# A change to a kernel

A Trainium2 kernel in raw Bass. Each change is traced through the code before it is run; then its result is given, and at the end why.

## The inputs

The reference program's inputs, by name, type and shape:

~~~text
x: float32 [8, 256, 128]
ctx_1024: float32 [8, 256, 128]
L0_attn_W_qkv: float32 [384, 128]
L0_attn_b_qkv: float32 [384]
L0_attn_W_out: float32 [128, 128]
L0_attn_b_out: float32 [128]
L0_xattn_Wq: float32 [128, 128]
L0_xattn_bq: float32 [128]
L0_xattn_Wk: float32 [128, 128]
L0_xattn_bk: float32 [128]
L0_xattn_Wv: float32 [128, 128]
L0_xattn_bv: float32 [128]
L0_ffn_scores: float32 [512, 8]
L0_ffn_expert_weights: float32 [512, 2]
L0_ffn_top_experts: int32 [512, 2]
L0_ffn_w1: float32 [128, 1024]
L0_ffn_w2: float32 [1024, 128]
L1_attn_W_qkv: float32 [384, 128]
L1_attn_b_qkv: float32 [384]
L1_xattn_Wq: float32 [128, 128]
L1_xattn_bq: float32 [128]
L1_xattn_Wk: float32 [128, 128]
L1_xattn_bk: float32 [128]
L1_xattn_Wv: float32 [128, 128]
L1_xattn_bv: float32 [128]
L1_xattn_Wo: float32 [128, 128]
L1_xattn_bo: float32 [128]
L1_ffn_routing_token: float32 [128]
L1_ffn_gamma_l: float32 [128]
L1_ffn_w1_l: float32 [64, 128]
L1_ffn_b1_l: float32 [64]
L1_ffn_w2_l: float32 [128, 64]
L1_ffn_b2_l: float32 [128]
L1_ffn_gamma_h: float32 [128]
L1_ffn_w1_h: float32 [512, 128]
L1_ffn_b1_h: float32 [512]
L1_ffn_w2_h: float32 [128, 512]
L1_ffn_b2_h: float32 [128]
~~~

## The kernel

This version passes the check below. Parts that the changes do not touch are left out, as marked.

~~~python
import concourse.bass as bass
from concourse import mybir
from contextlib import ExitStack
import numpy as np
fp32 = mybir.dt.float32
bf16 = mybir.dt.bfloat16
int32 = mybir.dt.int32
ALU = mybir.AluOpType
ACT = mybir.ActivationFunctionType
AX = mybir.AxisListType
B, S, D = 8, 256, 128
P = 128
NT = S // P
H, DH = 16, 8
HP = H // 2
# ... lines 16 to 21 left out
NG = H // G
EPS = 1e-5
L = 4
FT = 4
NF = 8
# ... lines 27 to 42 stand in the diff
def build(nc, t):
    ctx = ExitStack()
    with ctx:
        def sb(name, shape, dt=fp32):
            return ctx.enter_context(nc.sbuf_tensor(name + "_sb", shape, dt))
        def ps(name, shape, dt=fp32):
            return ctx.enter_context(nc.psum_tensor(name, shape, dt))
        def sem(name):
            return ctx.enter_context(nc.semaphore(name))
        x_all = sb("x_all", [P, B * NT, D])
        ctxT = sb("ctxT", [P, B * S])
        ident = sb("ident", [P, P])
        ident_bf = sb("ident_bf", [P, P], bf16)
        minus_half = sb("minus_half", [P, FT])
# ... lines 57 to 77 left out
        den_inv = sb("den_inv", [P, H, 2])
# ... lines 79 to 95 left out
        f_hT = probT[:, :, :, :].rearrange("p h t q -> p (h t q)").rearrange("p (f q) -> p f q", f=NF)
        f_w1 = sb("f_w1", [P, NF, P])
        f_w2 = sb("f_w2", [P, NF, D])
# ... lines 99 to 111 stand in the diff
        d_b1 = sb("d_b1", [P, NC])
# ... lines 113 to 123 stand in the diff
        s_row = row()
        shifted = row()
        e_row = row()
        k_inv = sb("k_inv", [B, S])
        min_junk = row()
# ... lines 129 to 133 left out
        at_one = row()
        n_at_one = sb("n_at_one", [B, 1])
        place = row()
# ... lines 137 to 144 stand in the diff
        s2_ps = [ps(f"s2_ps{i}", [P, NT, S]) for i in range(2)]
        pv_ps = [ps("pv_ps", [P, 2, S]), s1_ps[2]]
        prep_ps = ps("prep_ps", [P, 2, S])
        out_ps = ps("out_ps", [P, 512])
        prep_bf = prep_ps[:, :, :].bitcast(bf16)
        x_in = [sem(f"x_in{i}") for i in range(4)]
        w_in, w_cross_in, w_rest_in, b_rest_in = sem("w_in"), sem("w_cross_in"), sem("w_rest_in"), sem("b_rest_in")
        ctx_in = [sem(f"ctx_in{i}") for i in range(2)]
        kv_psum, kv_copied, v_ctx_ready = sem("kv_psum"), sem("kv_copied"), sem("v_ctx_ready")
        ones_ready, stack_clear = sem("ones_ready"), sem("stack_clear")
        filled = [sem(f"filled{i}") for i in range(3)]
        v_aug_ready, pool_const = sem("v_aug_ready"), sem("pool_const")
        stats_ready, mv_ready, rstd_step, rstd_ready, xn_ready = (
            sem("stats_ready"), sem("mv_ready"), sem("rstd_step"), sem("rstd_ready"), sem("xn_ready"))
        xnT_psum, xnT_ready, qk_psum, qk_ready = sem("xnT_psum"), sem("xnT_ready"), sem("qk_psum"), sem("qk_ready")
        part1_ready, rest_ready, parts_ready = sem("part1_ready"), sem("rest_ready"), sem("parts_ready")
        v_psum, v_ready = sem("v_psum"), sem("v_ready")
        bv_ready, fold_psum, bias_folded = sem("bv_ready"), sem("fold_psum"), sem("bias_folded")
        stacked, first_keys = [sem(f"stacked{i}") for i in range(3)], sem("first_keys")
        s1_psum, max_ready, maxT_psum, maxT_ready = sem("s1_psum"), sem("max_ready"), sem("maxT_psum"), sem("maxT_ready")
        max_in = [[sem(f"max_in{i}{hf}") for hf in range(2)] for i in range(3)]
        s2_psum, exp_ready, pv_psum, uT_ready = sem("s2_psum"), sem("exp_ready"), sem("pv_psum"), sem("uT_ready")
        u_psum, inv_ready, o_ready = sem("u_psum"), sem("inv_ready"), sem("o_ready")
        oT_psum, oT_ready, y_psum = sem("oT_psum"), sem("oT_ready"), sem("y_psum")
        biased, x_ready = sem("biased"), sem("x_ready")
        causal_step = sem("causal_step")
        sc_psum, mask_step, negmax1_ready, bias_ready, prob_ready = (
            sem("sc_psum"), sem("mask_step"), sem("negmax1_ready"), sem("bias_ready"), sem("prob_ready"))
        probT_psum, probT_ready, o1_psum, inv1_ready, x_mid = (
            sem("probT_psum"), sem("probT_ready"), sem("o1_psum"), sem("inv1_ready"), sem("x_mid"))
        f_in, f_stats_ready, f_mv_ready, f_rstd_ready, f_xn_ready = (
# ... lines 176 to 187 stand in the diff
            sem("weight_ready"), sem("w_psum"), sem("w_ready"), sem("x_final"))
        out_done = [sem(f"out_done{i}") for i in range(4)]
# ... lines 190 to 203 left out
        def v_count(n):
            return n + 1 if n < B else max(B, n + 1 - B)
# ... lines 206 to 208 left out
            return [n for n in (i + d, i + d + 1) if n - i == d + (n >= 3 * B) and in_middle(n)]
        FFN_STEP = B + 5
# ... lines 211 to 217 stand in the diff
            return n % B if n < 2 * B else (n + FT // NT) % B
        def tiles(n):
            return slice(NT * batch(n), NT * batch(n) + NT)
        def last_tiles(b):
            return tiles(3 * B + b)
# ... lines 223 to 229 left out
        def up_bank(c):
            return (s1_ps if c < NC else s2_ps)[c % 2][:, :, :].rearrange("p t q -> p (t q)")
        def heavy_bank(b):
            return s1_ps[b % 2][:, 0, :].rearrange("p (t d) -> p t d", d=D)
        def light_bank(b):
            return (prep_ps, out_ps2)[b % 2][:, 0, :].rearrange("p (t d) -> p t d", d=D)
        def split(eng, m):
# ... lines 237 to 244 left out
            eng.tensor_tensor(rest[:, :, :], qkf[:, u], parts[:, u, :, 0, :], ALU.subtract).then_inc(rest_ready, 1)
            eng.tensor_tensor(parts[:, u, :, 1, :], qkf[:, u], parts[:, u, :, 0, :], ALU.subtract).then_inc(rest_ready, 1)
            eng.wait_ge(rest_ready, 2 * n + 2)
            eng.tensor_tensor(parts[:, u, :, 2, :], rest[:, :, :], parts[:, u, :, 1, :], ALU.subtract).then_inc(parts_ready, 1)
            eng.wait_ge(parts_ready, n + 1)
        @block.sync
        def _(sp):
            def load_x(c):
                tiles = slice(4 * c, 4 * c + 4)
                sp.dma_start(x_all[:, tiles, :], t["x"].rearrange("b (t p) d -> p (b t) d", p=P)[:, tiles, :]).then_inc(x_in[c], 16)
# ... lines 255 to 301 left out
            for c in range(4):
                sp.wait_ge(x_final, 4 * c + 4)
                two = slice(last_tiles(2 * c).start, last_tiles(2 * c + 1).stop)
                sp.dma_start(t["out"].rearrange("b (t p) d -> p (b t) d", p=P)[:, two, :], x_all[:, two, :]).then_inc(out_done[c], 16)
# ... lines 306 to 308 left out
        def _(pool):
            pool.memset(ident[:, :], 0.0).then_inc(pool_const, 1)
            pool.memset(minus_half[:, :], -0.5).then_inc(pool_const, 1)
            pool.wait_ge(pool_const, 2)
            pool.affine_select(out=ident[:, :], in_=ident[:, :], compare_op=ALU.not_equal, fill=1.0, base=0,
                               pattern=[[-1, P]], channel_multiplier=1).then_inc(pool_const, 1)
            pool.wait_ge(pool_const, 3)
            pool.tensor_copy(ident_bf[:, :], ident[:, :]).then_inc(pool_const, 1)
            pool.memset(causal[:, :], 0.0).then_inc(causal_step, 1)
            pool.wait_ge(causal_step, 1)
            pool.affine_select(out=causal[:, :], in_=causal[:, :], compare_op=ALU.is_ge, fill=-1e30, base=0,
                               pattern=[[-1, P]], channel_multiplier=1).then_inc(causal_step, 1)
# ... lines 321 to 323 left out
            def rstd_step_(n):
# ... lines 325 to 328 left out
                pool.tensor_tensor(rstd[:, u, :], rstd[:, u, :], minus_half[:, 0:NT], ALU.pow).then_inc(rstd_ready, 1)
            def add_bias(m):
# ... lines 331 to 334 left out
                x2 = x_all[:, tiles(n), :]
                pool.tensor_tensor(x2, x2, b_vo[:, l, 1:2, :].broadcast_to([P, NT, D]), ALU.add).then_inc(biased, 1)
# ... lines 337 to 340 left out
            def v_ctx_bias(b):
                if b == 0:
# ... lines 343 to 367 stand in the diff
                pool.wait_ge(f_rstd_ready, 1)
# ... lines 369 to 374 stand in the diff
                            f_rstd_step()
                for n in range(lo, lo + B):
# ... lines 377 to 382 left out
                    elif 2 <= n < B or n >= B + AHEAD_C:
                        rstd_step_(item(n))
# ... lines 385 to 390 stand in the diff
                        v_ctx_bias(2 * (n - 3))
# ... lines 392 to 397 stand in the diff
                pool.tensor_tensor(h2, h2, d_b2[:, 0:1, :].broadcast_to([P, NT, D]), ALU.add).then_inc(heavy_ready, 1)
        @block.scalar
        def _(act):
            def exps(n, h):
                c = H * n + h
                act.wait_ge(s2_psum, c + 1)
                if c >= 8:
                    act.wait_ge(pv_psum, c // G - 1)
                act.activation(probT[:, c % 8], s2_ps[c % 2][:, :, :], ACT.Exp, scale=DH ** -0.5).then_inc(exp_ready, 1)
            def xnT_copy(n):
                bank = pv_ps[0] if in_middle(n) else prep_ps
                act.wait_ge(xnT_psum, n + 1)
                if n >= 2:
                    if (n - 2) // B == 1:
                        act.wait_ge(qk_psum, n - 1)
                    else:
                        act.wait_ge(v_psum, v_count(n - 2))
# ... lines 415 to 441 left out
            def u_copy(n):
                act.wait_ge(pv_psum, NG * n + NG)
                if n >= 2:
                    act.wait_ge(u_psum, n - 1)
                act.activation(uT[:, n % 2], pv_ps[0][:, :, :], ACT.Copy).then_inc(uT_ready, 1)
# ... lines 447 to 460 left out
            def xrT_copy(b):
                act.wait_ge(xrT_psum, b + 1)
                act.activation(xrT[:, S * b:S * b + S], prep_ps[:, 0, :], ACT.Copy).then_inc(xrT_ready, 1)
            def hidden(q, f):
                c = NC * q + f
                act.wait_ge(d_h_psum, c + 1)
                if q >= 2:
                    act.wait_ge(d_y_psum, 4 * (q - 1))
                act.activation(d_hT[:, q % 2, f, :], up_bank(c), ACT.Gelu, bias=d_b1[:, f:f + 1]).then_inc(d_h_ready, 1)
            def oT_copy(n):
                act.wait_ge(oT_psum, n + 1)
                if n >= 2:
                    act.wait_ge(y_psum, n - 1)
                act.activation(oT[:, n % 2, :], out_ps[:, 0:S], ACT.Copy).then_inc(oT_ready, 1)
# ... lines 475 to 505 left out
            for lo in MANY:
                if lo == B:
                    for i in range(B, 3 * B + 1):
# ... lines 509 to 520 left out
                        else:
                            if B <= i - 1 < 3 * B:
                                probT_copy(i - 1)
                            if i == B:
                                u_copy(B - 1)
# ... lines 526 to 528 left out
                                softmax_exps(i)
                            for n in ahead(i, 2):
# ... lines 531 to 549 stand in the diff
                            max_copy(i, 1)
                        if h == 4 and has(i, lo):
# ... lines 552 to 554 left out
                        for _ in range(KV_AT.get(i, ()).count(h)):
# ... lines 556 to 565 left out
                        if h == 11 and has(i - 1, lo):
                            oT_copy(i - 1)
                        if h == 15 and x is not None and has(i + 3, lo):
                            v_copy(i + 3)
                        if h == 0 and lo == B and has(i - 3, lo):
                            xrT_copy(i - 3 - B)
            def shift_exp(j):
                act.wait_ge(shifted_ready, j + 1)
                act.activation(e_row[:, :], shifted[:, :], ACT.Exp).then_inc(e_ready, 1)
            def branch_copies(q):
                for b in (2 * q, 2 * q + 1):
                    act.wait_ge(d_y_psum, 2 * b + 1)
# ... lines 578 to 594 stand in the diff
            dve.memset(one_rows[:, :], 1.0).then_inc(ones_ready, 1)
            def prepare_v_aug(slots, count):
# ... lines 597 to 600 left out
            def ln_stats(n):
# ... lines 602 to 604 left out
                if l == 1:
                    dve.wait_ge(x_ready, n - B + 1)
# ... lines 607 to 612 left out
                for k in range(NT):
                    dve.bn_stats(stats[:, u, k, :], x_all[:, tiles(n).start + k, :]).then_inc(stats_ready, 1)
# ... lines 615 to 627 left out
            def v_copy_ahead(m):
                n = item(m)
                dve.wait_ge(v_psum, v_count(n))
# ... lines 631 to 645 left out
            def normalise(n):
                u = n % 2
                dve.wait_ge(u_psum, n + 1)
                if n >= 2:
                    dve.wait_ge(oT_psum, n - 1)
                strips = out_ps[:, :].rearrange("p (j e) -> p j e", e=32)
                dve.reciprocal(den_inv[:, :, :], strips[:, :, DH:2 * UW:UW]).then_inc(inv_ready, 1)
                dve.wait_ge(inv_ready, n + 1)
                dve.tensor_tensor(o_tok[:, u].rearrange("p t (j s d) -> p (t j) s d", s=2, d=DH),
                                  strips[:, :, 0:2 * UW].rearrange("p j (s e) -> p j s e", e=UW)[:, :, :, 0:DH],
                                  den_inv[:, :, :].unsqueeze(3).broadcast_to([P, H, 2, DH]), ALU.mult).then_inc(o_ready, 1)
            def residual(n):
                dve.wait_ge(y_psum, n + 1)
                dve.wait_ge(biased, n + 1)
                x2 = x_all[:, tiles(item(n)), :]
                dve.tensor_tensor(x2, out_ps[:, 0:S].rearrange("p (t d) -> p t d", d=D), x2, ALU.add).then_inc(x_ready, 1)
# ... lines 662 to 669 left out
            def softmax_bias(n):
# ... lines 671 to 688 left out
                dve.tensor_scalar(negbias[:, r % 2, :], negbias_raw[:, r % 2, :], D ** -0.5, None,
                                  ALU.mult).then_inc(bias_ready, 1)
# ... lines 691 to 701 left out
            def f_norm_stats():
                dve.wait_ge(x_mid, FT // NT)
                for k in range(FT):
                    dve.bn_stats(f_stats[:, k, :], x_all[:, k, :]).then_inc(f_stats_ready, 1)
# ... lines 706 to 708 left out
            def f_apply():
                dve.wait_ge(f_rstd_ready, 2)
                for k in range(FT):
                    dve.tensor_scalar(f_xn[:, k, :], x_all[:, k, :], f_mv[:, k, 0:1], f_rstd[:, k:k + 1],
                                      ALU.subtract, ALU.mult).then_inc(f_xn_ready, 1)
                dve.wait_ge(f_in, 48)
                dve.tensor_tensor(f_wsum[:, :], f_ew[:, :, 0], f_ew[:, :, 1], ALU.add).then_inc(f_wsum_ready, 1)
            def f_residual(k):
# ... lines 717 to 719 left out
                dve.scalar_tensor_tensor(out=x_all[:, k, :], in0=out_ps[:, S:S + D], scalar=f_wsum[:, k:k + 1],
                                         in1=x_all[:, k, :], op0=ALU.mult, op1=ALU.add).then_inc(f_x, 1)
            def z_norm_stats(b):
                dve.wait_ge(x_ready, B + b + 1)
                for k in range(NT):
                    dve.bn_stats(z_stats[:, b % 2, k, :], x_all[:, last_tiles(b).start + k, :]).then_inc(z_stats_ready, 1)
# ... lines 726 to 753 stand in the diff
                dve.tensor_scalar(d_w1[:, NC - 1, :], d_w1[:, NC - 1, :], gamma[:, 1:2], D ** 0.5, ALU.mult, ALU.mult).then_inc(d_folded, 1)
                dve.memset(ones[:, :], 1.0).then_inc(s_row_ready, 1)
                dve.memset(k_inv[:, :], 1.0 / KEFF).then_inc(s_row_ready, 1)
                dve.memset(level[:, 0:1], S / KEFF * float(np.exp(LEVEL0))).then_inc(chain, 1)
            for lo in MANY:
                if lo == B:
                    fold_gamma()
                    for i in range(B, 3 * B + 1):
                        if i == B:
                            normalise(B - 1)
# ... lines 764 to 786 left out
                for i in steps_of(lo):
                    x = prepared(i, lo)
                    for h in range(H):
# ... lines 790 to 802 left out
                        if h == 4 and has(i - 1, lo):
                            normalise(i - 1)
# ... lines 805 to 811 left out
                        if h == 15 and has(i - 1, lo):
                            residual(i - 1)
                        if lo == B and has(i - 2, lo):
# ... lines 815 to 823 stand in the diff
            dve.tensor_reduce(shift[:, :], s_row[:, :], axis=AX.X, op=ALU.max).then_inc(s_row_ready, 1)
            dve.wait_ge(s_row_ready, 4)
            dve.tensor_scalar(shift[:, :], shift[:, :], 0.0, -LEVEL0, ALU.min, ALU.add).then_inc(s_row_ready, 1)
# ... lines 827 to 848 stand in the diff
                    dve.wait_ge(chain, steps + 2 * j + 1)
# ... lines 850 to 858 stand in the diff
                bits = level[:, a:a + 1].bitcast(int32)
                dve.wait_ge(chain, steps + 2 * j + 1)
                dve.tensor_scalar(exponent[:, :], bits, 23, None, ALU.logical_shift_right).then_inc(shift_step, 1)
                dve.tensor_scalar(bits, bits, 0x7FFFFF, 0x3F800000, ALU.bitwise_and, ALU.bitwise_or).then_inc(chain, 1)
                dve.wait_ge(shift_step, 3 * j + 1)
                dve.tensor_scalar(expo_f[:, :], exponent[:, :], LN2, -127 * LN2 - LEVEL0, ALU.mult, ALU.add).then_inc(shift_step, 1)
                dve.wait_ge(shift_step, 3 * j + 2)
                dve.tensor_tensor(shift[:, :], shift[:, :], expo_f[:, :], ALU.add).then_inc(shift_step, 1)
                dve.wait_ge(shift_step, 3 * j + 3)
# ... lines 868 to 876 stand in the diff
                                     op1=ALU.mult, accum_out=n_at_one[:, :]).then_inc(pick_step, 1)
            dve.reciprocal(inv_level[:, :], last_level).then_inc(score_step, 1)
            dve.wait_ge(pick_step, 2)
            dve.tensor_tensor_scan(out=place[:, :], data0=ones[:, :], data1=at_one[:, :], initial=0.0, op0=ALU.mult,
                                   op1=ALU.add).then_inc(pick_step, 1)
            dve.tensor_scalar(n_at_one[:, :], n_at_one[:, :], float(TOPK), None, ALU.is_le).then_inc(pick_step, 1)
            dve.wait_ge(score_step, 1)
            dve.tensor_scalar(score[:, :], e_row[:, :], inv_level[:, :], 1.0, ALU.mult, ALU.min).then_inc(score_step, 1)
            dve.wait_ge(pick_step, 4)
            dve.scalar_tensor_tensor(out=at_one[:, :], in0=place[:, :], scalar=float(TOPK), in1=at_one[:, :], op0=ALU.is_le,
                                     op1=ALU.mult).then_inc(pick_step, 1)
            dve.wait_ge(score_step, 2)
            dve.tensor_scalar(weight[:, :], score[:, :], -1.0, 1.0, ALU.mult, ALU.add).then_inc(score_step, 1)
            dve.wait_ge(pick_step, 5)
            dve.scalar_tensor_tensor(out=at_one[:, :], in0=highest[:, :], scalar=n_at_one[:, :], in1=at_one[:, :], op0=ALU.mult,
                                     op1=ALU.max).then_inc(pick_step, 1)
            dve.wait_ge(score_step, 3)
            dve.tensor_tensor(weight[:, :], weight[:, :], score[:, :], ALU.add).then_inc(score_step, 1)
            dve.wait_ge(pick_step, 6)
            dve.wait_ge(score_step, 4)
            dve.tensor_tensor(weight[:, :], at_one[:, :], weight[:, :], ALU.mult).then_inc(weight_ready, 1)
            dve.wait_ge(w_psum, 1)
            dve.tensor_copy(w_tok[:, :, :].rearrange("p t b -> p (t b)"), pv_ps[1][:, 0, 0:NT * B]).then_inc(w_ready, 1)
            dve.wait_ge(w_ready, 1)
            for b in range(B):
                for k in range(NT):
                    c = NT * b + k
                    if k == 0:
                        dve.wait_ge(heavy_ready, b + 1)
                        dve.wait_ge(light_done, b + 1)
                    x1 = x_all[:, last_tiles(b).start + k, :]
                    dve.scalar_tensor_tensor(out=x1, in0=heavy[:, c, :], scalar=w_tok[:, k, b:b + 1], in1=x1,
                                             op0=ALU.mult, op1=ALU.add).then_inc(x_final, 1)
        @block.tensor
        def _(pe):
# ... lines 912 to 943 left out
            def v_project(n):
                u, l = n % 2, n // B
                bank = pv_ps[1] if in_middle(n) else prep_ps
                for k in range(NT):
                    src = xnT[:, u, k * P:(k + 1) * P] if l in SELF else ctxT[:, S * batch(n) + k * P:S * batch(n) + (k + 1) * P]
# ... lines 949 to 993 left out
            def weighted_sum(n, g):
                pe.wait_ge(exp_ready, H * n + G * (g + 1))
                if g == 0:
                    pe.wait_ge(v_ready, v_count(item(n)))
                    if n >= 1:
                        pe.wait_ge(uT_ready, n)
                v_cols = v_aug[:, n % 4].rearrange("p t h e -> p t (h e)")
                for k in range(NT):
                    for q in range(G):
                        h, j = G * g + q, q ^ (g % 2)
                        first = 32 * h - UW * (q % 2)
                        i = pe.matmul(pv_ps[0][32 * j:32 * j + 32, g // 2, :], v_cols[:, k, first:first + 32], probT[:, h % 8, k, :],
                                      start=(g % 2 == 0 and k == 0), stop=(g % 2 == 1 and k == NT - 1))
                i.then_inc(pv_psum, 1)
            def u_transpose(n):
                pe.wait_ge(uT_ready, n + 1)
                if n >= 1:
                    pe.wait_ge(x_ready, n)
                for k in range(NT):
                    for hf in range(2):
                        c = (2 * k + hf) * P
                        i = pe.transpose(out_ps[:, c:c + P], uT[:, n % 2, hf, k * P:(k + 1) * P], ident[:, :])
                i.then_inc(u_psum, 1)
            def o_transpose(n):
                pe.wait_ge(o_ready, n + 1)
                for k in range(NT):
                    i = pe.transpose(out_ps[:, k * P:(k + 1) * P], o_tok[:, n % 2, k, :], ident[:, :])
                i.then_inc(oT_psum, 1)
            def xr_transpose(b):
                pe.wait_ge(xr_ready, b + 1)
                for k in range(NT):
                    i = pe.transpose(prep_ps[:, 0, k * P:(k + 1) * P], xr[:, b % 2, k, :], ident[:, :])
                i.then_inc(xrT_psum, 1)
            def out_project(n):
                pe.wait_ge(oT_ready, n + 1)
                for k in range(NT):
# ... lines 1030 to 1035 stand in the diff
                    if c >= 2:
                        pe.wait_ge(d_h_ready, c - 1)
                    pe.matmul(up_bank(c), d_w1[:, f, :], xrT[:, 2 * S * q:2 * S * (q + 1)],
                              start=True, stop=True).then_inc(d_h_psum, 1)
            def scores_one(n):
# ... lines 1041 to 1044 left out
                for k in range(NT):
                    w = P if n >= 2 * B and k == 0 else S
                    keys = k_ctx[:, S * batch(n):S * batch(n) + S] if n < 2 * B else qkf[:, u, 1, 0:w]
                    i = pe.matmul(s1_ps[r % 2][:, k, 0:w], qkf[:, u, 0, k * P:(k + 1) * P], keys, start=True, stop=True)
# ... lines 1049 to 1061 left out
            def weighted_sum_one(n):
# ... lines 1063 to 1066 left out
                else:
                    pe.wait_ge(v_ready, v_count(n))
# ... lines 1069 to 1100 left out
            for lo in MANY:
                if lo == B:
                    for i in range(B, 3 * B + 1):
# ... lines 1104 to 1129 left out
                        if i == B:
                            pe.wait_ge(exp_ready, H * B)
# ... lines 1132 to 1138 left out
                        for n in ahead(i, 1):
                            if n >= 2 * B:
                                pe.wait_ge(v_ready, v_count(n - 1))
# ... lines 1142 to 1146 left out
                        if i == B:
                            o_transpose(B - 1)
# ... lines 1149 to 1155 stand in the diff
                    x = prepared(i, lo)
                    if i == B:
                        pe.wait_ge(probT_ready, 2 * B)
                        pe.wait_ge(xnT_ready, 3 * B + AHEAD_C)
                        pe.wait_ge(v_ready, v_count(3 * B + AHEAD_C - 1))
                        pe.wait_ge(x_mid, 2 * B)
                    if x == B:
                        pe.wait_ge(w_rest_in, 16)
                    for h in range(H):
# ... lines 1165 to 1177 stand in the diff
                            if prep_free:
                                pe.wait_ge(*prep_free)
                            max_transpose(i, 1)
                            prep_free = (maxT_ready, 2 * i + 2)
                        if h == 3 and has(i - 1, lo):
                            u_transpose(i - 1)
# ... lines 1184 to 1188 left out
                        if h % G == 1 and h >= G and has(i, lo):
                            weighted_sum(i, h // G - 1)
# ... lines 1191 to 1199 left out
                        if h == 11 and has(i - 1, lo):
                            o_transpose(i - 1)
                        if h == 10 and has(i + 1, lo):
# ... lines 1203 to 1205 left out
                            prep_free = (maxT_ready, 2 * (i + 1) + 1)
                        for _ in range(KV_AT.get(i, ()).count(h)):
                            kv_project(kv_done)
                            kv_done += 1
                        if h == 14 and x is not None and x // B != 1:
# ... lines 1211 to 1213 left out
                            prep_free = (v_ready, v_count(x))
                        if h == 15 and has(i - 1, lo):
                            out_project(i - 1)
                        if h == 15 and lo == B and has(i - 2, lo) and i - 2 < lo + B - 1:
                            if prep_free:
# ... lines 1219 to 1237 stand in the diff
                    if b >= 2:
                        pe.wait_ge(light_done, b - 1)
                        pe.wait_ge(heavy_copied, b - 1)
                    toks = [slice((NT * e + k) * P, (NT * e + k + 1) * P) for k in range(NT)]
                    for k in range(NT):
                        for f in range(NC - 1):
# ... lines 1244 to 1269 stand in the diff
    perm = np.arange(D).reshape(HP, 2, DH).transpose(1, 2, 0).reshape(-1)
    o_order = np.array([[(4 * (2 * hf + ((j & 1) ^ s)) + (j ^ (j & 1) ^ s)) * DH + d for s in range(2) for d in range(DH)]
# ... lines 1272 to 1291 left out
    out["d_w1"] = np.concatenate([i["L1_ffn_w1_h"].T, pad(i["L1_ffn_w1_l"].T, 1)], 1).reshape(D, NC, P)
    out["d_w2"] = np.concatenate([i["L1_ffn_w2_h"].T, pad(i["L1_ffn_w2_l"].T, 0)], 0).reshape(NC, P, D).transpose(1, 0, 2)
# ... lines 1294 to 1308 left out
~~~

## The check

Each version is built for the chip and then run in the instruction-level simulator with its race detector on. The run must end, and the outputs must be finite and agree with the reference within bounds. A version can fail by a data race, a semaphore race, a deadlock, NaN or inf, wrong values, a read of memory that it has not written, or a refusal by the build. The simulator fills memory that was never written with NaN and refuses most reads of bytes that still belong to an earlier tile.

## Change 1, to the kernel above

~~~diff
--- before.py
+++ after.py
@@ -27,16 +27,15 @@
 NC = 5
 KEFF = 144.0
 TOPK = 128
-NEVER = -3e38
-TOP_HALVES_AHEAD = (3, 1)
+JUST_BELOW = -1e-37
+NEVER_ABOVE = 3e38
 BLOCKS = (25, 24)
 LEVEL0 = 62.0
-SHIFT_AT = (2, 4)
+RANKED = 5
 TOP = 80.0
 LN2 = float(np.log(2.0))
 KV_AT = {-2: (15, 15, 15), -1: (1, 4, 7, 10, 13)}
 FIRST = (0, 1, B)
-UP_AT = (2, 5, 8, 12, 14)
 AHEAD = 2
 AHEAD_C = 3
 SELF = (0, 2)
@@ -99,13 +98,17 @@
         f_ew = sb("f_ew", [P, FT, 2])
         f_wsum = sb("f_wsum", [P, FT])
         route = sb("route", [P, D])
+        s_raw = sb("s_raw", [P, B, NT])
         s_tok = sb("s_tok", [P, B, NT])
-        z = sb("z", [P, 2, NT, D])
+        rank_mask = sb("rank_mask", [P, NT, S])
+        rank_junk = sb("rank_junk", [P, S])
+        rank = sb("rank", [P, NT, B])
         z_stats = sb("z_stats", [P, 2, NT, 6])
         z_mv = sb("z_mv", [P, B, NT, 2])
         z_rstd = sb("z_rstd", [P, B, NT])
         s_junk = sb("s_junk", [P, D])
         rnorm = sb("rnorm", [P, B, NT])
+        xr_scale = sb("xr_scale", [P, B, NT])
         xr = sb("xr", [P, 2, NT, D])
         xrT = sb("xrT", [P, B * S])
         d_w1 = sb("d_w1", [P, NC, P])
@@ -113,11 +116,11 @@
         d_w2 = sb("d_w2", [P, NC, D])
         d_b2 = sb("d_b2", [P, 2, D])
         gamma = sb("gamma", [P, 2])
-        late = sb("late", [P, 8 * NC * P + 11 * S])
+        late = sb("late", [P, 8 * NC * P + 9 * S])
         stack_free = late[:, :]
         d_hT = stack_free[:, 0:8 * NC * P].rearrange("p (u f q) -> p u f q", u=2, f=NC)
         heavy = ctxT[:, :].rearrange("p (t d) -> p t d", d=D)
-        rows_free = iter(range(8 * NC * P, 8 * NC * P + 11 * S, S))
+        rows_free = iter(range(8 * NC * P, 8 * NC * P + 9 * S, S))
         def row():
             first = next(rows_free)
             return stack_free[0:B, first:first + S]
@@ -137,8 +140,6 @@
         highest = row()
         inv_level = sb("inv_level", [B, 1])
         score = row()
-        work = [row(), row()]
-        top8 = sb("top8", [B, 8])
         weight = row()
         w_tok = sb("w_tok", [P, NT, B])
         s1_ps = [ps(f"s1_ps{i}", [P, NT, S]) for i in range(3)]
@@ -176,12 +177,13 @@
             sem("f_in"), sem("f_stats_ready"), sem("f_mv_ready"), sem("f_rstd_ready"), sem("f_xn_ready"))
         f_xnT_psum, f_xnT_ready, f_h_psum, f_h_ready, f_y_psum, f_wsum_ready, f_x = (
             sem("f_xnT_psum"), sem("f_xnT_ready"), sem("f_h_psum"), sem("f_h_ready"), sem("f_y_psum"), sem("f_wsum_ready"), sem("f_x"))
-        d_in, d_folded, s_tok_ready, z_stats_ready, z_mv_ready, z_ready, rn_step, rn_ready = (
-            sem("d_in"), sem("d_folded"), sem("s_tok_ready"), sem("z_stats_ready"), sem("z_mv_ready"), sem("z_ready"), sem("rn_step"), sem("rn_ready"))
+        d_in, d_folded, s_tok_ready, z_stats_ready, z_mv_ready, s_raw_ready, rn_step, rn_ready = (
+            sem("d_in"), sem("d_folded"), sem("s_tok_ready"), sem("z_stats_ready"), sem("z_mv_ready"), sem("s_raw_ready"), sem("rn_step"), sem("rn_ready"))
+        mask_ready, others_psum, rank_ready, rank_psum = sem("mask_ready"), sem("others_psum"), sem("rank_ready"), sem("rank_psum")
         xr_ready, xrT_psum, xrT_ready, light_bias = sem("xr_ready"), sem("xrT_psum"), sem("xrT_ready"), sem("light_bias")
         d_h_psum, d_h_ready, d_y_psum, light_done, heavy_copied, heavy_ready = (
             sem("d_h_psum"), sem("d_h_ready"), sem("d_y_psum"), sem("light_done"), sem("heavy_copied"), sem("heavy_ready"))
-        shift_step, top_step, pick_step, score_step = sem("shift_step"), sem("top_step"), sem("pick_step"), sem("score_step")
+        shift_step, pick_step, score_step = sem("shift_step"), sem("pick_step"), sem("score_step")
         s_row_psum, s_row_ready, chain, shifted_ready, e_ready = (
             sem("s_row_psum"), sem("s_row_ready"), sem("chain"), sem("shifted_ready"), sem("e_ready"))
         weight_ready, w_psum, w_ready, x_final = (
@@ -211,7 +213,7 @@
         def at(lo, first, second):
             return second if lo else first
         def steps_of(lo):
-            return range(-3, B) if lo == 0 else range(B - 1, 2 * B + 2)
+            return range(-3, B) if lo == 0 else range(B - 1, 2 * B)
         def item(m):
             return m if m < B else m + 2 * B
         def batch(n):
@@ -343,25 +345,47 @@
                     pool.wait_ge(b_rest_in, 16)
                 pool.wait_ge(kv_copied, 2 * b + 2)
                 pool.tensor_tensor(v_ctx[:, b], v_ctx[:, b], b_vo[:, 1, 0:1, :].broadcast_to([P, NT, D]), ALU.add).then_inc(v_ctx_ready, 1)
+            def mask_of_ranks():
+                pool.memset(rank_mask[:, :, :], 0.0).then_inc(mask_ready, 1)
+                pool.wait_ge(mask_ready, 1)
+                for k in range(NT):
+                    pool.affine_select(out=rank_mask[:, k, :], in_=rank_mask[:, k, :], compare_op=ALU.is_ge, fill=JUST_BELOW,
+                                       base=-k * P, pattern=[[1, S]], channel_multiplier=-1).then_inc(mask_ready, 1)
+                    pool.wait_ge(mask_ready, 2 * k + 2)
+                    pool.affine_select(out=rank_mask[:, k, :], in_=rank_mask[:, k, :], compare_op=ALU.not_equal, fill=NEVER_ABOVE,
+                                       base=-k * P, pattern=[[1, S]], channel_multiplier=-1).then_inc(mask_ready, 1)
             def z_norms(b):
-                if b == 0:
-                    pool.wait_ge(d_in, 96)
                 pool.wait_ge(z_mv_ready, NT * (b + 1))
                 rs, rn, var = z_rstd[:, b, :], rnorm[:, b, :], z_mv[:, b, :, 1]
                 pool.tensor_scalar(rs, var, EPS, None, ALU.add).then_inc(rn_step, 1)
-                pool.wait_ge(rn_step, 5 * b + 1)
+                pool.wait_ge(rn_step, 6 * b + 1)
                 pool.tensor_tensor(rs, rs, minus_half[:, 0:NT], ALU.pow).then_inc(rn_step, 1)
-                pool.wait_ge(rn_step, 5 * b + 2)
+                pool.wait_ge(rn_step, 6 * b + 2)
+                pool.wait_ge(s_raw_ready, NT * (b + 1))
+                pool.tensor_tensor(s_tok[:, b, :], s_raw[:, b, :], rs, ALU.mult).then_inc(s_tok_ready, 1)
                 pool.tensor_tensor(rn, var, rs, ALU.mult).then_inc(rn_step, 1)
-                pool.wait_ge(rn_step, 5 * b + 3)
+                pool.wait_ge(rn_step, 6 * b + 3)
                 pool.tensor_tensor(rn, rn, rs, ALU.mult).then_inc(rn_step, 1)
-                pool.wait_ge(rn_step, 5 * b + 4)
+                pool.wait_ge(rn_step, 6 * b + 4)
                 pool.tensor_scalar(rn, rn, float(D), 1e-24, ALU.mult, ALU.max).then_inc(rn_step, 1)
-                pool.wait_ge(rn_step, 5 * b + 5)
-                pool.tensor_tensor(rn, rn, minus_half[:, 0:NT], ALU.pow).then_inc(rn_ready, 1)
-                pool.wait_ge(z_ready, b + 1)
+                pool.wait_ge(rn_step, 6 * b + 5)
+                pool.tensor_tensor(rn, rn, minus_half[:, 0:NT], ALU.pow).then_inc(rn_step, 1)
+                pool.wait_ge(rn_step, 6 * b + 6)
+                pool.tensor_tensor(xr_scale[:, b, :], rn, rs, ALU.mult).then_inc(rn_ready, 1)
+            def light_bias_(b):
+                if b == 0:
+                    pool.wait_ge(d_in, 96)
+                pool.wait_ge(xr_ready, b + 1)
                 x2 = x_all[:, last_tiles(b), :]
                 pool.tensor_tensor(x2, x2, d_b2[:, 1:2, :].broadcast_to([P, NT, D]), ALU.add).then_inc(light_bias, 1)
+            def xr_last():
+                b = B - 1
+                pool.wait_ge(rn_ready, B)
+                pool.wait_ge(xrT_psum, b - 1)
+                for k in range(NT):
+                    i = pool.tensor_scalar(xr[:, b % 2, k, :], x_all[:, last_tiles(b).start + k, :], z_mv[:, b, k, 0:1], xr_scale[:, b, k:k + 1],
+                                           ALU.subtract, ALU.mult)
+                i.then_inc(xr_ready, 1)
             def f_rstd_step():
                 pool.wait_ge(f_mv_ready, FT)
                 pool.tensor_scalar(f_rstd[:, :], f_mv[:, :, 1], EPS, None, ALU.add).then_inc(f_rstd_ready, 1)
@@ -369,6 +393,7 @@
                 pool.tensor_tensor(f_rstd[:, :], f_rstd[:, :], minus_half[:, :], ALU.pow).then_inc(f_rstd_ready, 1)
             for lo in MANY:
                 if lo == B:
+                    mask_of_ranks()
                     for n in range(B, 3 * B + AHEAD_C):
                         rstd_step_(n)
                         if n == B + 6:
@@ -385,6 +410,8 @@
                     add_bias(n)
                     if lo == B and n >= lo + 5:
                         z_norms(n - lo - 5)
+                    if lo == B and n >= lo + 6:
+                        light_bias_(n - lo - 6)
                     if n not in FIRST:
                         split(pool, n)
                     if lo == 0 and B // 2 > n - 3 >= 0:
@@ -392,6 +419,11 @@
                         v_ctx_bias(2 * (n - 3) + 1)
             for b in range(3, B):
                 z_norms(b)
+                if b < B - 1:
+                    light_bias_(b - 1)
+            xr_last()
+            light_bias_(B - 2)
+            light_bias_(B - 1)
             for b in range(B):
                 pool.wait_ge(heavy_copied, b + 1)
                 h2 = heavy[:, NT * b:NT * b + NT, :]
@@ -531,19 +563,12 @@
                                 xnT_copy(n)
                             if i == B:
                                 oT_copy(B - 1)
-                ups = 0
                 kv_done = 0 if lo == 0 else B
                 for i in steps_of(lo):
                     x = prepared(i, lo)
                     for h in range(H):
                         if has(i, lo):
                             exps(i, h)
-                        if i == 2 * B and h in UP_AT:
-                            if ups == 0:
-                                act.wait_ge(d_in, 96)
-                                act.wait_ge(s2_psum, 2 * H * B)
-                            hidden(0, ups)
-                            ups += 1
                         if h == 1 and has(i - 1, lo):
                             u_copy(i - 1)
                         if h == 3 and has(i, lo):
@@ -578,17 +603,26 @@
                     act.activation(heavy[:, NT * b:NT * b + NT, :], heavy_bank(b), ACT.Copy).then_inc(heavy_copied, 1)
                     act.wait_ge(d_y_psum, 2 * b + 2)
                     act.activation(x_all[:, last_tiles(b), :], light_bank(b), ACT.Copy).then_inc(light_done, 1)
-            for q in range(4):
-                for f in range(NC):
-                    if (q, f) == SHIFT_AT:
-                        shift_exp(1)
-                    if q >= 1:
-                        hidden(q, f)
-                if q == 0:
-                    xrT_copy(B - 1)
-                    shift_exp(0)
-                if q >= 1:
-                    branch_copies(q - 1)
+            def hiddens(q, chunks):
+                for f in chunks:
+                    hidden(q, f)
+            u_copy(2 * B - 1)
+            act.wait_ge(d_in, 96)
+            hiddens(0, (0, 1))
+            oT_copy(2 * B - 1)
+            xrT_copy(B - 3)
+            hiddens(0, (2, 3))
+            xrT_copy(B - 2)
+            hiddens(0, (4,))
+            hiddens(1, range(NC))
+            shift_exp(0)
+            branch_copies(0)
+            xrT_copy(B - 1)
+            hiddens(2, range(NC))
+            branch_copies(1)
+            shift_exp(1)
+            hiddens(3, range(NC))
+            branch_copies(2)
             branch_copies(3)
         @block.vector
         def _(dve):
@@ -726,28 +760,34 @@
                 for k in range(NT):
                     dve.wait_ge(z_stats_ready, NT * b + k + 1)
                     dve.bn_aggr(z_mv[:, b, k, :], z_stats[:, b % 2, k, :]).then_inc(z_mv_ready, 1)
-            def z_apply(b):
-                dve.wait_ge(rn_step, 5 * b + 2)
-                for k in range(NT):
-                    i = dve.tensor_scalar(z[:, b % 2, k, :], x_all[:, last_tiles(b).start + k, :], z_mv[:, b, k, 0:1], z_rstd[:, b, k:k + 1],
-                                          ALU.subtract, ALU.mult)
-                i.then_inc(z_ready, 1)
             def z_route(b):
                 if b == 0:
                     dve.wait_ge(d_in, 96)
-                dve.wait_ge(z_ready, b + 1)
+                dve.wait_ge(z_mv_ready, NT * (b + 1))
                 for k in range(NT):
                     c = NT * b + k
                     if c >= 1:
-                        dve.wait_ge(s_tok_ready, c)
-                    dve.scalar_tensor_tensor(out=s_junk[:, :], in0=z[:, b % 2, k, :], scalar=1.0, in1=route[:, :], op0=ALU.mult,
-                                             op1=ALU.mult, accum_out=s_tok[:, b, k:k + 1]).then_inc(s_tok_ready, 1)
+                        dve.wait_ge(s_raw_ready, c)
+                    dve.scalar_tensor_tensor(out=s_junk[:, :], in0=x_all[:, last_tiles(b).start + k, :], scalar=z_mv[:, b, k, 0:1], in1=route[:, :],
+                                             op0=ALU.subtract, op1=ALU.mult, accum_out=s_raw[:, b, k:k + 1]).then_inc(s_raw_ready, 1)
+            def xr_apply(b):
                 dve.wait_ge(rn_ready, b + 1)
                 if b >= 2:
                     dve.wait_ge(xrT_psum, b - 1)
                 for k in range(NT):
-                    i = dve.tensor_scalar(xr[:, b % 2, k, :], z[:, b % 2, k, :], rnorm[:, b, k:k + 1], None, ALU.mult)
+                    i = dve.tensor_scalar(xr[:, b % 2, k, :], x_all[:, last_tiles(b).start + k, :], z_mv[:, b, k, 0:1], xr_scale[:, b, k:k + 1],
+                                          ALU.subtract, ALU.mult)
                 i.then_inc(xr_ready, 1)
+            def ranks(b):
+                if b == 0:
+                    dve.wait_ge(mask_ready, 2 * NT + 1)
+                dve.wait_ge(others_psum, b + 1)
+                for k in range(NT):
+                    c = NT * b + k
+                    if c >= 1:
+                        dve.wait_ge(rank_ready, c)
+                    dve.scalar_tensor_tensor(out=rank_junk[:, :], in0=s1_ps[2][:, 0, :], scalar=s_tok[:, b, k:k + 1], in1=rank_mask[:, k, :],
+                                             op0=ALU.subtract, op1=ALU.is_gt, accum_out=rank[:, k, b:b + 1]).then_inc(rank_ready, 1)
             def fold_gamma():
                 dve.wait_ge(d_in, 96)
                 dve.tensor_scalar(d_w1[:, 0:NC - 1, :], d_w1[:, 0:NC - 1, :], gamma[:, 0:1], D ** 0.5, ALU.mult, ALU.mult).then_inc(d_folded, 1)
@@ -815,9 +855,20 @@
                             if h == 3:
                                 z_norm_stats(i - 2 - B)
                             if h == 7:
-                                z_apply(i - 2 - B)
-                            if h == 13:
                                 z_route(i - 2 - B)
+                            if h == 12:
+                                xr_apply(i - 2 - B)
+                        if i == 2 * B - 1 and h % 3 == 2:
+                            ranks(h // 3)
+            z_norm_stats(B - 2)
+            z_route(B - 2)
+            normalise(2 * B - 1)
+            ranks(RANKED)
+            xr_apply(B - 2)
+            residual(2 * B - 1)
+            z_norm_stats(B - 1)
+            z_route(B - 1)
+            ranks(B - 2)
             dve.wait_ge(s_row_psum, 1)
             dve.tensor_copy(s_row[:, :], pv_ps[0][0:B, 0, :]).then_inc(s_row_ready, 1)
             dve.wait_ge(s_row_ready, 3)
@@ -827,22 +878,10 @@
             dve.wait_ge(s_row_ready, 5)
             def reshift():
                 dve.tensor_scalar(shifted[:, :], s_row[:, :], shift[:, 0:1], TOP, ALU.subtract, ALU.min).then_inc(shifted_ready, 1)
-            def top_half(m):
-                r = m // 2
-                src = s_row[:, :] if r == 0 else work[(r - 1) % 2][:, :]
-                if m >= 1:
-                    dve.wait_ge(top_step, m)
-                if m % 2 == 0:
-                    dve.max(out=top8[:, :], in_=src).then_inc(top_step, 1)
-                else:
-                    dve.match_replace(out=work[r % 2][:, :], in_to_replace=top8[:, :], in_values=src,
-                                      imm_value=NEVER).then_inc(top_step, 1)
             reshift()
-            steps, halves = 0, 0
+            ranks(B - 1)
+            steps = 0
             for j, count in enumerate(BLOCKS):
-                for _ in range(TOP_HALVES_AHEAD[j]):
-                    top_half(halves)
-                    halves += 1
                 dve.wait_ge(e_ready, j + 1)
                 for k in range(count):
                     a = steps % 2
@@ -850,9 +889,6 @@
                     dve.scalar_tensor_tensor(out=min_junk[:, :], in0=e_row[:, :], scalar=level[:, a:a + 1], in1=k_inv[:, :],
                                              op0=ALU.min, op1=ALU.mult, accum_out=level[:, 1 - a:2 - a]).then_inc(chain, 1)
                     steps += 1
-                    if halves < 2 * (TOPK // 8) - sum(TOP_HALVES_AHEAD[j + 1:]):
-                        top_half(halves)
-                        halves += 1
                 a = steps % 2
                 if j == len(BLOCKS) - 1:
                     break
@@ -868,9 +904,8 @@
                 reshift()
                 dve.wait_ge(chain, steps + 2 * j + 2)
                 dve.tensor_scalar(level[:, a:a + 1], level[:, a:a + 1], float(np.exp(LEVEL0)), None, ALU.mult).then_inc(chain, 1)
-            dve.wait_ge(top_step, 2 * (TOPK // 8))
-            dve.tensor_scalar(highest[:, :], work[(TOPK // 8 - 1) % 2][:, :], NEVER, None, ALU.is_equal).then_inc(pick_step, 1)
-            assert halves == 2 * (TOPK // 8)
+            dve.wait_ge(rank_psum, 1)
+            dve.tensor_scalar(highest[:, :], s1_ps[2][0:B, 1, :], TOPK - 0.5, None, ALU.is_lt).then_inc(pick_step, 1)
             dve.wait_ge(chain, steps + 2 * (len(BLOCKS) - 1) + 1)
             last_level = level[:, steps % 2:steps % 2 + 1]
             dve.scalar_tensor_tensor(out=at_one[:, :], in0=e_row[:, :], scalar=last_level, in1=ones[:, :], op0=ALU.is_ge,
@@ -1030,6 +1065,20 @@
                     i = pe.matmul(out_ps[:, k * D:(k + 1) * D], oT[:, n % 2, k * P:(k + 1) * P], w_att[:, item(n) // B, 3, :],
                                   start=True, stop=True)
                 i.then_inc(y_psum, 1)
+            def spread_scores(b):
+                pe.wait_ge(s_tok_ready, b + 1)
+                if b == 0:
+                    pe.wait_ge(max_ready, 2 * H * B)
+                if b >= 1:
+                    pe.wait_ge(rank_ready, NT * b)
+                for k in range(NT):
+                    i = pe.transpose(s1_ps[2][:, 0, k * P:(k + 1) * P], s_tok[:, b, k:k + 1].broadcast_to([P, P]), ident[:, :])
+                i.then_inc(others_psum, 1)
+            def rank_transpose():
+                pe.wait_ge(rank_ready, NT * B)
+                for k in range(NT):
+                    i = pe.transpose(s1_ps[2][0:B, 1, k * P:(k + 1) * P], rank[:, k, :], ident[:, :])
+                i.then_inc(rank_psum, 1)
             def up(q, chunks=range(NC)):
                 for f in chunks:
                     c = NC * q + f
@@ -1149,7 +1198,6 @@
                             out_project(B - 1)
                     pe.wait_ge(prob_ready, NT * 2 * B)
                     pe.wait_ge(v_ready, v_count(3 * B + AHEAD_C - 1))
-                ups = 0
                 prep_free = (qk_ready, 2 * (3 * B + AHEAD_C)) if lo else None
                 kv_done = 0 if lo == 0 else B
                 for i in steps_of(lo):
@@ -1165,13 +1213,8 @@
                         if (i, h) == (0, 0):
                             pe.wait_ge(kv_copied, 2 * B)
                         both_scores(i, h, has(i, lo), has(i + 1, lo))
-                        if i == 2 * B and h in UP_AT:
-                            if ups == 0:
-                                pe.wait_ge(d_folded, 2)
-                                pe.wait_ge(xrT_ready, 2)
-                                pe.wait_ge(max_ready, 2 * H * B)
-                            up(0, [ups])
-                            ups += 1
+                        if i == 2 * B - 1 and h % 3 == 2:
+                            spread_scores(h // 3)
                         if h == 1 and has(i - 1, lo):
                             weighted_sum(i - 1, 3)
                         if h == 3 and has(i, lo):
@@ -1219,19 +1262,12 @@
                                 pe.wait_ge(*prep_free)
                             xr_transpose(i - 2 - B)
                             prep_free = (xrT_ready, i - 2 - B + 1)
-            pe.wait_ge(x_ready, 2 * B)
-            pe.wait_ge(v_ready, v_count(4 * B - 1))
-            pe.wait_ge(maxT_ready, 4 * B)
-            pe.wait_ge(max_ready, 2 * H * B)
-            pe.wait_ge(exp_ready, 2 * H * B)
-            pe.wait_ge(uT_ready, 2 * B)
             def weight_transpose():
                 pe.wait_ge(weight_ready, 1)
                 for k in range(NT):
                     i = pe.transpose(pv_ps[1][:, 0, k * B:(k + 1) * B], weight[:, k * P:(k + 1) * P], ident[0:B, 0:B])
                 i.then_inc(w_psum, 1)
             def down(q):
-                pe.wait_ge(xrT_ready, B)
                 for e in range(2):
                     b = 2 * q + e
                     pe.wait_ge(d_h_ready, NC * (q + 1))
@@ -1244,26 +1280,51 @@
                             i = pe.matmul(heavy_bank(b)[:, k, :], d_hT[:, q % 2, f, toks[k]], d_w2[:, f, :],
                                           start=(f == 0), stop=(f == NC - 2))
                     i.then_inc(d_y_psum, 1)
-                    if b == B - 1:
-                        weight_transpose()
                     pe.wait_ge(light_bias, b + 1)
                     for k in range(NT):
                         pe.matmul(light_bank(b)[:, k, :], ident[:, :], x_all[:, last_tiles(b).start + k, :], start=True, stop=False)
                         i = pe.matmul(light_bank(b)[:, k, :], d_hT[:, q % 2, NC - 1, toks[k]], d_w2[:, NC - 1, :],
                                       start=False, stop=True)
                     i.then_inc(d_y_psum, 1)
-            pe.wait_ge(s_tok_ready, NT * B)
-            for k in range(NT):
-                i = pe.transpose(pv_ps[0][0:B, 0, k * P:(k + 1) * P], s_tok[:, :, k], ident[:, :])
-            i.then_inc(s_row_psum, 1)
+            def s_rows():
+                pe.wait_ge(s_tok_ready, B)
+                pe.wait_ge(uT_ready, 2 * B)
+                for k in range(NT):
+                    i = pe.transpose(pv_ps[0][0:B, 0, k * P:(k + 1) * P], s_tok[:, :, k], ident[:, :])
+                i.then_inc(s_row_psum, 1)
+            pe.wait_ge(d_folded, 2)
+            pe.wait_ge(xrT_ready, 2)
+            up(0, (0, 1))
+            weighted_sum(2 * B - 1, 3)
+            spread_scores(RANKED)
+            u_transpose(2 * B - 1)
+            o_transpose(2 * B - 1)
+            pe.wait_ge(maxT_ready, 4 * B)
+            up(0, (2, 3))
+            out_project(2 * B - 1)
+            spread_scores(B - 2)
+            pe.wait_ge(xrT_ready, B - 2)
+            xr_transpose(B - 2)
+            up(0, (4,))
+            pe.wait_ge(xrT_ready, 4)
+            pe.wait_ge(exp_ready, 2 * H * B)
+            up(1, (0, 1, 2))
+            s_rows()
+            spread_scores(B - 1)
+            up(1, (3, 4))
             pe.wait_ge(xrT_ready, B - 1)
+            pe.wait_ge(x_ready, 2 * B)
+            down(0)
+            rank_transpose()
+            pe.wait_ge(light_done, 1)
             xr_transpose(B - 1)
-            for q in range(5):
-                if 1 <= q < 4:
-                    pe.wait_ge(xrT_ready, 2 * q + 2)
-                    up(q)
-                if q >= 1:
-                    down(q - 1)
+            up(2)
+            down(1)
+            pe.wait_ge(xrT_ready, B)
+            up(3)
+            down(2)
+            down(3)
+            weight_transpose()
 def laid_out(i):
     def pad(a, axis):
         return np.concatenate([a, np.zeros(a.shape[:axis] + (P - a.shape[axis],) + a.shape[axis + 1:], a.dtype)], axis)
~~~

### Trace

**Step 1. The hunks in order.**
- Constants: JUST_BELOW, NEVER_ABOVE and RANKED come in. NEVER, TOP_HALVES_AHEAD, SHIFT_AT and UP_AT go out.
- Tensors: `s_raw`, `rank_mask`, `rank_junk`, `rank` and `xr_scale` are added. `z`, `work` and `top8` leave, and `late` drops from 11 to 9 rows.
- Semaphores: `s_raw_ready`, `mask_ready`, `others_psum`, `rank_ready` and `rank_psum` are added. `z_ready` and `top_step` leave.
- `steps_of(8)` becomes range(7, 16).
- Pool: mask builder, `z_norms` with six rn_steps, `light_bias_`, `xr_last`.
- Scalar: `hidden(0, …)` leaves the loop and a flat tail follows.
- Vector: `z_apply` goes, `xr_apply` and `ranks` arrive, a tail follows, and top_half goes.
- Tensor: `spread_scores` and `rank_transpose` on `s1_ps[2]`, then a new flat tail. A block of six waits is deleted.

**Step 2. Rows and space.** The printed `row()` calls that remain are s_row, shifted, e_row, min_junk, at_one, place, highest, score and weight: nine. With the two `work` rows the old total was eleven. The iterator does not run dry. Removed are 2048 B (`late`), 2048 B (`z`) and `top8`. Added are 2048 + 1024 + three small tensors, so the space shrinks.

**Step 3. Mask.** `mask_ready` counts memset 1, then 2 and 3 for k=0, 4 and 5 for k=1. The waits are 1, 2k+2 = 2 and 4, and 5 in `ranks(0)`. The affine value is j − kP − p. Later tokens keep 0.0, earlier ones get -1e-37, the token itself gets 3e38. So `(other - self) > mask` counts strictly larger scores plus equal earlier ones. Rank below 127.5 gives exactly 128 tokens. The values mean what the old match_replace result meant.

**Step 4. z_norms.** The increments per b on rn_step are add, pow, var·rs, ·rs, scale/max, pow: six. The waits 6b+1 to 6b+6 agree. `s_tok` is s_raw·rs, after rn_step 6b+2 and `s_raw_ready` 2(b+1). xr becomes (x − mean)·(rn·rs), algebraically the old z·rnorm. `s_tok_ready` now rises once per b, and its readers ask b+1 and B. They agree.

**Step 5. Does Pool wait on something behind it?** z_norms(0) sits at n=13, where it sat before. It needs `z_route(0)`, Vector i=10 h=7. Vector then asks `rn_ready` 1 at h=12. light_bias_(0) at n=14 asks `xr_ready` 1, from i=10, while z_norms(1) just before it already needs i=11. So `split` gets no later wait than z_norms gives. After the loop: z_norms(3), bias 2, up to z_norms(6), bias 5, z_norms(7), xr_last, bias 6, bias 7. Eight biases in order, no cycle.

**Step 6. `xr_ready` from two engines.** Vector raises it for b=0..6, Pool for b=7. Can Pool's increment stand in for xr_apply(6)? `xr_last` waits `rn_ready` 8, which needs `s_raw_ready` 16 from `z_route(7)`. That follows `xr_apply(6)` on Vector, whose queue the Trainium skill gives as strict FIFO. So xr_ready is 7 before Pool adds. The slot xr[:, 1] was read by xr_transpose(5), and `pool.wait_ge(xrT_psum, b - 1)` asks 6. It closes. Both scalars and the SBUF operands are legal on Pool.

**Step 7. Ranking in the loop.** At i=15, h=2, 5, 8, 11, 14 give b=0..4 on both Tensor and Vector. RANKED=5 continues, then 6 and 7. spread(0) waits `max_ready` 256, so no reader of pass-one scores remains in s1_ps[2]. spread(b) waits rank_ready 2b, all reads of the previous b. ranks(b) waits others_psum b+1. For b=4, z_norms(4) depends on i=14 work only. normalise(14) at Vector h=4 needs u_transpose(14) at Tensor h=3, behind spread(0), which does not need it. No loop forms. The operand mix is one PSUM tensor, one SBUF tensor and an SBUF scalar, which the Trainium skill's one-PSUM-input limit for VectorE allows. The broadcast transpose reads a step-0 row and writes 128 columns; both halves fill before the read.

**Step 8. Scalar's dropped wait.** `act.wait_ge(s2_psum, 2*H*B)` went with hidden(0). exps(15, 15) waits s2_psum 256 in the same queue. Closed.

**Step 9. Tail, first half.**
- Tensor: up c=0,1 into s1_ps[0], s1_ps[1]; weighted_sum(15,3); spread(5); u_transpose(15) (uT_ready 16, x_ready 15); o_transpose(15); up c=2,3 (d_h_ready 1, 2); out_project(15); spread(6) (rank_ready 12); xr_transpose(6) after xrT_ready 6; up c=4.
- Scalar: u_copy(15), c=0,1, oT_copy(15), xrT_copy(5), c=2,3, xrT_copy(6), c=4. Loop copies ended at b=4 (i=15), so none is missing.
- Vector: z_route(6), normalise(15), ranks(5), xr_apply(6), residual(15), z_route(7), ranks(6).

Each wait names something earlier on the other queues. In particular, normalise(15) precedes ranks(5), but spread(5) does not need it.

**Step 10. Tail, second half.** up c=5 goes to s2_ps[1] after exp_ready 256. s_rows writes pv_ps[0] after uT_ready 16. spread(7) asks rank_ready 14. Scalar's c=8,9 need that.

**Step 11. Can down(1) overwrite prep_ps under `xrT_copy(7)`?** `pe.wait_ge(xrT_ready, B)` comes only after down(1), and b=2 writes `light_bank(2)` = prep_ps. Its own waits, light_done 1 and d_h_ready 10, would not cover it. But up(2) runs first: c=14 waits d_h_ready 13, that is hidden c=12. Scalar issues `xrT_copy(B - 1)` before `hiddens(2, …)`, and the Trainium skill gives ScalarE a strict FIFO. The read is over by then.

**Step 12. d_hT reuse and the end.** hidden(2) asks d_y_psum 4 (down 0), hidden(3) asks 8 (down 1), which Tensor issues before up(3). down(2) needs light_done 3 and 4 from branch_copies(1); down(3) needs 5 and 6 from branch_copies(2). weight_transpose rewrites s1_ps[2] after weight_ready, which follows Vector's read into `highest`. shift_exp(1) needs block one on Vector, which asks nothing of later Tensor work. It drains.

**Step 13. x_all.** z_route, xr_apply and xr_last read a batch before `light_bias_` waits xr_ready b+1. Tensor's identity matmul waits light_bias; Scalar overwrites after d_y_psum. Ordered.

**Step 14. Weighing.** No fault was found. The riskiest access is down(1)'s write to prep_ps after xr_transpose(7), closed by `pe.wait_ge(d_h_ready, c - 1)` in up(2). Second is the shared xr_ready, closed by z_norms(7)'s s_raw_ready wait. Left-out loop lines keyed to i ≥ 16 stay unseen. The forecast is a pass.

Verdict before the run: it passes the check (chance of passing: 83 in 100).

### Result

The version passed the check. It also gave the right result on a Trainium2 chip.

## Why change 1 passed

A near version failed with a data race:

~~~text
PsumBankConflict: PSUM bank conflict (core 0): Activation READ(prep_ps) and the earlier PE WRITE(prep_ps) both use PSUM bank 6, partitions 0-31, and nothing orders them: the earlier instruction is PE instruction #2136 and engine Activation is only synchronized with PE instructions through #2134.
Prior Instruction I-7243 :  PE Matmult out=[dt.float32@prep_ps_set+128:[[512, 128], [1, 128]]] in=[dt.float32@ident_sb_set:[[128, 128], [1, 128]], dt.float32@xr_sb_set+384:[[512, 128], [1, 128]]] start_tensor_calc=True stop_tensor_calc=True is_transpose=True tile_size=(128, 128) tile_position=(0, 0)  update:S[xrT_psum]++1
[cut]
~~~

From that version to this one:

~~~diff
--- before.py
+++ after.py
@@ -1301,5 +1301,4 @@
             o_transpose(2 * B - 1)
             pe.wait_ge(maxT_ready, 4 * B)
-            xr_transpose(B - 3)
             up(0, (2, 3))
             out_project(2 * B - 1)
~~~

The easiest place to break is the hand-unrolled tail, where `prep_ps` passes between TensorE transposes and ScalarE copies one batch at a time.

The two loops end at different batches. On TensorE, `i - 2 < lo + B - 1` holds at i=15, so the loop's last call is xr_transpose(5). On ScalarE, `xrT_copy(i - 3 - B)` reaches only b=4, so the tail must copy b=5 and must not transpose it again. The passing tail does this: `xrT_copy(B - 3)`, then on TensorE `pe.wait_ge(xrT_ready, B - 2)` (value 6) before `xr_transpose(B - 2)`.

The near version had a second `xr_transpose(B - 3)` before `up(0, (2, 3))`. xrT_copy(5) waits for xrT_psum 6, which the loop's transpose already met, and nothing holds the repeat back until that copy has read. The message fits: the write's source is `xr_sb_set+384`, slot 1, k=1, so an odd batch, and it updates `xrT_psum`. ScalarE knew TensorE only through #2134, which fits o_transpose, the wait of the oT_copy just before. The read is thus likely xrT_copy(5).

The deciding rule comes from the message and the PSUM page: two engines may not touch one bank and quadrant unordered.

The trace in hindsight. The forecast was right. Steps 9 and 11 carried it: step 9 noted that "Loop copies ended at b=4 (i=15)" and listed the wait on xrT_ready 6, and step 11 ordered down(1) behind xrT_copy(7). Step 9 never counted the loop's own transposes to b=5, which is the count the near version got wrong. Of the six deleted waits, the ones on x_ready (16), v_ready and maxT_ready were not followed. Step 10 rested on the left-out definition of `out_ps2`. The pass settles, in the simulator and for the result on the chip, the doubts about shared `xr_ready`, the rank mask and tail deadlock.

To carry over. When a loop is shortened and its last trips are written out by hand, count on each engine which batch the loop's last trip handles, and check that the loop and the tail together issue each producer and each consumer exactly once.
